# A change to a kernel

A Trainium2 kernel in raw Bass. Each change is traced through the code before it is run; then its result is given, and at the end why.

## The inputs

From the reference program:

~~~python
kernel_name = 'mk_metaformer_d2_conv_nhwc512_r4_b62b75'
~~~

The reference program's inputs, by name, type and shape:

~~~text
x: float32 [2, 16, 64, 128]
L0_conv_pos_bias: float32 [8, 64, 7]
L0_conv_W_qkv: float32 [128, 384]
L0_conv_W_out: float32 [128, 128]
L0_ffn_gate_w: float32 [8, 128]
L0_ffn_gate_b: float32 [8]
L0_ffn_sw1: float32 [2, 512, 128]
L0_ffn_sb1: float32 [2, 512]
L0_ffn_sw2: float32 [2, 128, 512]
L0_ffn_sb2: float32 [2, 128]
L0_ffn_rw1: float32 [8, 512, 128]
L0_ffn_rb1: float32 [8, 512]
L0_ffn_rw2: float32 [8, 128, 512]
L0_ffn_rb2: float32 [8, 128]
L1_conv_mask: float32 [1, 16, 1, 64, 64]
L1_conv_Wq: float32 [128, 128]
L1_conv_bq: float32 [128]
L1_conv_Wk: float32 [128, 128]
L1_conv_bk: float32 [128]
L1_conv_Wv: float32 [128, 128]
L1_conv_bv: float32 [128]
L1_conv_Wp: float32 [128, 128]
L1_conv_bp: float32 [128]
L1_conv_pos_bias: float32 [8, 64, 64]
L1_ffn_gate_w: float32 [8, 128]
L1_ffn_base_w1: float32 [8, 256, 128]
L1_ffn_spline_w1: float32 [8, 256, 128, 8]
L1_ffn_scaler_w1: float32 [8, 256, 128]
L1_ffn_base_w2: float32 [8, 256, 128]
L1_ffn_spline_w2: float32 [8, 256, 128, 8]
L1_ffn_scaler_w2: float32 [8, 256, 128]
L1_ffn_base_w3: float32 [8, 128, 256]
L1_ffn_spline_w3: float32 [8, 128, 256, 8]
L1_ffn_scaler_w3: float32 [8, 128, 256]
~~~

## The kernel

This version passes the check below. Parts that the changes do not touch are left out, as marked.

~~~python
from contextlib import ExitStack
import concourse.bass as bass
import numpy as np
from concourse import mybir
F32 = mybir.dt.float32
U32 = mybir.dt.uint32
I32 = mybir.dt.int32
ACT = mybir.ActivationFunctionType
ALU = mybir.AluOpType
X = mybir.AxisListType.X
P = 128
TOKENS = 2048
TILES = TOKENS // P
GROUP = 4
TURNS = TILES // GROUP
HEADS = 8
DK = 16
PAIRS = HEADS // 2
BLK = 64
NEIGH = 3
FAR = -1.0e30
WINDOWS = 16
EXPERTS = 8
# ... lines 24 to 30 left out
FEAT = BASES + 1
# ... lines 32 to 36 left out
CHOICES = 2
SLOT_TILES = CHOICES * TOKENS // P + EXPERTS - 1
SLOTS = SLOT_TILES * P
KNOTS_PER_UNIT = 2.5
# ... lines 41 to 47 stand in the diff
C_LANE = C_TILE + SLOT_TILES
C_END = C_LANE + 1
class Count:
    def __init__(self, sem, per_turn, credit=0):
        self.sem, self.per_turn, self.credit = sem, per_turn, credit
    def give_credit(self, eng):
# ... lines 54 to 59 stand in the diff
    def after(self, ins):
        ins.then_inc(self.sem, 1)
        self.done += 1
        self.eng.wait_ge(self.sem, self.turn * self.per_turn + self.done if self.per_turn else self.done)
def layer_norm_stats(sb, sem, tag, x_sb, eps):
    stats = sb(f"{tag}_stats", [P, TILES, 6])
    moments = sb(f"{tag}_moments", [P, TILES, 2])
    dev = sb(f"{tag}_dev", [P, TILES])
    rstd = sb(f"{tag}_rstd", [P, TILES])
    s_stats, s_mom, s_dev, s_rstd = (sem(f"{tag}_{n}") for n in ("s_stats", "s_mom", "s_dev", "s_rstd"))
    def vector(eng):
        for t in range(TILES):
            eng.bn_stats(stats[:, t, :], x_sb[:, t, :]).then_inc(s_stats, 1)
        for t in range(TILES):
            eng.wait_ge(s_stats, t + 1)
            eng.bn_aggr(moments[:, t, :], stats[:, t, :]).then_inc(s_mom, 1)
        eng.wait_ge(s_mom, TILES)
        eng.tensor_scalar(dev[:, :], moments[:, :, 1], eps, None, ALU.add).then_inc(s_mom, 1)
        eng.wait_ge(s_dev, 1)
        eng.reciprocal(rstd[:, :], dev[:, :]).then_inc(s_rstd, 1)
        eng.wait_ge(s_rstd, 1)
    def scalar(eng):
# ... lines 82 to 329 stand in the diff
    level = sb(f"{tag}_level", shape)
    rank = sb(f"{tag}_rank", [P, TILES, EXPERTS])
    other = scores.unsqueeze(2).to_broadcast(shape)
    own = scores.unsqueeze(3).to_broadcast(shape)
    first = earlier.rearrange("p (a b) -> p a b", b=EXPERTS).unsqueeze(1).to_broadcast(shape)
    eng.tensor_tensor(above[:, :, :, :], other, own, ALU.is_gt)
    chain.after(eng.tensor_tensor(level[:, :, :, :], other, own, ALU.is_equal))
    chain.after(eng.tensor_tensor(level[:, :, :, :], level[:, :, :, :], first, ALU.mult))
# ... lines 338 to 344 stand in the diff
            return own.enter_context(nc.sbuf_tensor(f"f0_{name}", shape, dt))
        def ps(name, shape):
            return own.enter_context(nc.psum_tensor(f"f0_{name}", shape, F32))
        def sem(name):
            return ctx.enter_context(nc.semaphore(f"f0_{name}"))
        ALL = EXPERTS + SHARED
        moments, rstd, stats_vector, stats_scalar = layer_norm_stats(sb, sem, "ln", x_sb, 1e-5)
        xn = sb("xn", [P, TILES, P])
        nT = sb("nT", [P, TILES, P])
        gate = sb("gate", [P, 2 * EXPERTS])
        b2 = sb("b2", [ALL, P])
        probs = sb("probs", [P, TILES, EXPERTS])
        top = sb("top", [P, TILES])
        mix = sb("mix", [P, TILES, ALL])
# ... lines 359 to 367 left out
        STEPS = 2 * TURNS
        s_small = sem("s_small")
        s_w = [Count(sem(f"s_w{i}"), 16) for i in range(2)]
        normed = sem("normed")
        turned = sem("turned")
        turned_out = sem("turned_out")
# ... lines 374 to 376 left out
        mixed = sem("mixed")
# ... lines 378 to 381 left out
        up = Count(sem("up"), STEPS * CH0)
        acted = Count(sem("acted"), STEPS * CH0, credit=4)
        down = Count(sem("down"), STEPS, credit=TURNS + 1)
        added = Count(sem("added"), STEPS * GROUP, credit=2 * GROUP)
        cols = Count(sem("cols"), 2)
        s_chain = sem("chain")
        with nc.Block() as block:
            @block.sync
# ... lines 390 to 395 stand in the diff
                        eng.dma_start(wt[a][:, :], d["experts0"][bass.ds(2 * i + a, 1), :, :])\
                           .then_inc(s_w[a].sem, 16)
            @block.tensor
            def _(eng):
                acted.give_credit(eng)
                added.give_credit(eng)
                eng.wait_ge(s_small, 32)
                for g in range(TURNS):
                    if g >= 1:
                        eng.wait_ge(turned_out, g)
                    for t in range(GROUP):
                        eng.wait_ge(normed, g * GROUP + t + 1)
                        mm = eng.transpose(ps_t[:, t, :], xn[:, g * GROUP + t, :], ident)
                    mm.then_inc(turned, 1)
                eng.wait_ge(turned_out, TURNS)
                for t in range(TILES):
                    mm = eng.matmul(ps_g[:, t, :], nT[:, t, :], gate[:, 0:EXPERTS], start=True, stop=True)
                mm.then_inc(gated, 1)
                eng.wait_ge(mixed, 1)
                for g in range(TURNS):
# ... lines 416 to 419 left out
                    mm.then_inc(mixT_mm, 1)
# ... lines 421 to 536 left out
    gate = sem("gate")
# ... lines 538 to 542 left out
        shape = [P, PAIRS, 2, BLK]
# ... lines 544 to 574 left out
def route(nc, ctx, x_sb, consts, d, slots_dram, place, lots, shares):
    ident = consts[:, C_ID:C_ID + P]
    with ExitStack() as own:
        def sb(name, shape, dt=F32):
            return own.enter_context(nc.sbuf_tensor(f"rt_{name}", shape, dt))
        def ps(name, shape):
            return own.enter_context(nc.psum_tensor(f"rt_{name}", shape, F32))
        def sem(name):
            return ctx.enter_context(nc.semaphore(f"rt_{name}"))
        moments, rstd, stats_vector, stats_scalar = layer_norm_stats(sb, sem, "ln", x_sb, 1e-5)
        wide = [P, TILES, EXPERTS]
        xn = sb("xn", [P, TILES, P])
        nT = sb("nT", [P, TILES, P])
        gate = sb("gate", [P, EXPERTS])
# ... lines 589 to 594 left out
        total = sb("total", wide)
# ... lines 596 to 598 left out
        before = sb("before", [P, EXPERTS, EXPERTS])
# ... lines 600 to 607 left out
        normed = sem("normed")
        turned = sem("turned")
        turned_out = sem("turned_out")
# ... lines 611 to 613 left out
        s_gap = sem("s_gap")
# ... lines 615 to 617 left out
        s_chain = sem("chain")
        with nc.Block() as block:
# ... lines 620 to 651 left out
            def _(eng):
# ... lines 653 to 693 left out
                for k in range(CHOICES):
                    chain.after(eng.tensor_tensor(picked[:, :, :], choice[k][:, :, :], base[:, :, :], ALU.mult))
                    chain.after(eng.tensor_reduce(total[:, :, k], picked[:, :, :], X, ALU.add))
                    eng.tensor_copy(place[k][:, :], total[:, :, k]).then_inc(placed, 1)
                shape = [P, SLOT_TILES, EXPERTS]
                chain.after(eng.tensor_tensor(begun[:, :, :], start[:, :].unsqueeze(1).to_broadcast(shape),
                                              starts.unsqueeze(2).to_broadcast(shape), ALU.is_le))
                chain.after(eng.tensor_reduce(owner[:, :], begun[:, :, :], X, ALU.add))
                chain.after(eng.tensor_scalar(owner[:, :], owner[:, :], float(P), consts[:, C_LANE:C_LANE + 1],
                                              ALU.mult, ALU.add))
                chain.after(eng.tensor_scalar(lots[:, :], owner[:, :], -float(P), None, ALU.add))
                eng.wait_ge(s_exp, 1)
                chain.after(eng.tensor_scalar(value[0][:, :], value[1][:, :], 1.0, None, ALU.add))
                chain.after(eng.reciprocal(shares[0][:, :], value[0][:, :]))
                chain.after(eng.tensor_tensor(shares[1][:, :], value[1][:, :], shares[0][:, :], ALU.mult))
            @block.gpsimd
            def _(eng):
                eng.wait_ge(placed, CHOICES)
                for k in range(CHOICES):
                    for t in range(TILES):
                        eng.indirect_dma_start(
# ... lines 715 to 728 stand in the diff
    def give_credit(self, eng):
        for s in self.sems:
            eng.sem_inc(s, self.credit)
    def of(self, n):
        return self.sems[n % 2]
    def wait(self, eng, turn, n):
        eng.wait_ge(self.sems[n % 2], turn * 16 + (16 * (n // 2 + 1) + self.credit))
def spline_experts(nc, ctx, ident, slots_dram, y_dram, w12_dram, w3_dram, lots):
    with ExitStack() as own:
        def sb(name, shape, dt=F32):
            return own.enter_context(nc.sbuf_tensor(f"kan_{name}", shape, dt))
        def ps(name, shape):
            return own.enter_context(nc.psum_tensor(f"kan_{name}", shape, F32))
        def sem(name):
            return ctx.enter_context(nc.semaphore(f"kan_{name}"))
        def pair(name, credit=0):
            return ArrivalCount(sem(name + "0"), sem(name + "1"), credit)
# ... lines 746 to 755 left out
            def __init__(self, tag, n, ahead):
                self.t = [sb(f"{tag}t{i}", [P, BASES, n]) for i in range(ahead)] * (3 - ahead)
                self.f = [sb(f"{tag}f{i}", [P, BASES, n]) for i in range(ahead)] * (3 - ahead)
                self.s = [sb(f"{tag}s{i}", [P, n]) for i in range(2)]
                self.near = sb(tag + "near", [P, BASES, n])
                self.far = sb(tag + "far", [P, BASES, n])
                self.turned = TileCount(sem(tag + "turned"))
                self.dist = TileCount(sem(tag + "dist"))
                self.near_square = TileCount(sem(tag + "near_square"))
                self.far_square = TileCount(sem(tag + "far_square"))
                self.near_cube = TileCount(sem(tag + "near_cube"))
                self.far_cube = TileCount(sem(tag + "far_cube"))
                self.near_part = TileCount(sem(tag + "near_part"))
                self.silu = TileCount(sem(tag + "silu"))
                self.ready = TileCount(sem(tag + "ready"))
                self.used = TileCount(sem(tag + "used"))
        px, ph = Part("x", P, 2), Part("h", FF1, 1)
        ps_x = [ps(f"ps_x{i}", [P, P]) for i in range(2)]
# ... lines 774 to 779 left out
        gate = sem("gate")
# ... lines 781 to 798 left out
        with nc.Block() as block:
# ... lines 800 to 846 left out
                def step(turn, n):
                    fetch_x(turn, n + 4)
                    fetch12(turn, n + 2)
                    fetch3(turn, n + 1)
                    store(turn, n - 1)
# ... lines 852 to 856 left out
            def _(eng):
# ... lines 858 to 860 left out
                def turn_x(turn, n):
                    if exists(turn, n):
                        in_x.wait(eng, turn, n)
                        px.silu.wait(eng, turn, n - 2)
                        px.dist.wait(eng, turn, n - 2)
                        eng.transpose(ps_x[n % 2][:, :], slot_x[n % 2][:, :], ident).then_inc(px.turned.sem, 1)
                def layers12(turn, n):
                    if exists(turn, n):
# ... lines 869 to 877 left out
                        mm.then_inc(px.used.sem, 1)
                def turn_h(turn, n):
                    h_ok.wait(eng, turn, n)
                    u_ok.wait(eng, turn, n - 1)
                    ph.silu.wait(eng, turn, n - 1)
                    for k in range(CH1):
                        mm = eng.transpose(ps_ht[:, k, :], h[:, k * P:(k + 1) * P], ident)
                    mm.then_inc(ph.turned.sem, 1)
                def layer3(turn, n):
                    if exists(turn, n):
# ... lines 888 to 891 left out
                        for k in range(CH1):
                            for c in range(FEAT):
                                cols = slice(k * P, (k + 1) * P)
                                lhs = ph.f[n % 2][:, c, cols] if c < BASES else ph.s[n % 2][:, cols]
                                at = (k * FEAT + c) * P
                                mm = eng.matmul(ps_y[:, :], lhs, w3[n % 2][:, at:at + P],
                                                start=(k + c == 0), stop=(k == CH1 - 1 and c == BASES))
                        mm.then_inc(ph.used.sem, 1)
                turn_x(0, 0)
                turn_x(0, 1)
                layers12(0, 0)
# ... lines 903 to 910 stand in the diff
            @block.scalar
            def _(eng):
                px.near_cube.give_credit(eng)
# ... lines 914 to 922 left out
                def distances_x(turn, n):
                    if exists(turn, n):
                        px.turned.wait(eng, turn, n)
# ... lines 926 to 930 left out
                        ins.then_inc(px.dist.sem, 1)
                def silu_x(turn, n):
                    if exists(turn, n):
                        px.turned.wait(eng, turn, n)
                        px.used.wait(eng, turn, n - 2)
                        eng.activation(px.s[n % 2][:, :], ps_x[n % 2][:, :], ACT.Silu).then_inc(px.silu.sem, 1)
# ... lines 937 to 973 left out
                def step(turn, n):
                    half(turn, n)
                    take_h(turn, n)
                    near_part(px, turn, n + 2)
                    distances_x(turn, n + 3)
                    near_square(ph, turn, n)
                    far_square(ph, turn, n)
                    store(turn, n - 1)
                    near_part(ph, turn, n)
                    silu_x(turn, n + 2)
                    near_square(px, turn, n + 3)
                    far_square(px, turn, n + 3)
# ... lines 986 to 1036 left out
                def step(turn, n):
                    product(turn, n)
                    near_cube(px, turn, n + 2)
                    distances_h(turn, n)
                    far_cube(px, turn, n + 2)
                    bases(px, turn, n + 2, 2)
                    near_cube(ph, turn, n)
                    far_cube(ph, turn, n)
                    bases(ph, turn, n, 1)
                tiles(eng, step)
def combine(nc, ctx, x_sb, y_dram, place, shares, out):
    with ExitStack() as own:
        y = [own.enter_context(nc.sbuf_tensor(f"y{k}", [P, TILES, P], F32)) for k in range(CHOICES)]
        fetched = [ctx.enter_context(nc.semaphore(f"fetched{g}")) for g in range(TURNS)]
        added = ctx.enter_context(nc.semaphore("y_added"))
        stored = ctx.enter_context(nc.semaphore("stored"))
        out_v = out.rearrange("(t p) c -> p t c", p=P)
        with nc.Block() as block:
# ... lines 1055 to 1063 left out
            def _(eng):
                for t in range(TILES):
                    if t % GROUP == 0:
                        eng.wait_ge(fetched[t // GROUP], 16 * CHOICES * GROUP)
                    for k in range(CHOICES):
                        if k:
                            eng.wait_ge(added, CHOICES * t + k)
                        eng.scalar_tensor_tensor(x_sb[:, t, :], y[k][:, t, :], shares[k][:, t:t + 1],
                                                 x_sb[:, t, :], ALU.mult, ALU.add).then_inc(added, 1)
            @block.sync
            def _(eng):
                for g in range(TURNS):
                    at = slice(g * GROUP, (g + 1) * GROUP)
                    eng.wait_ge(added, CHOICES * GROUP * (g + 1))
                    eng.dma_start(out_v[:, at, :], x_sb[:, at, :]).then_inc(stored, 16)
                eng.wait_ge(stored, 16 * TURNS)
def build(nc, d, out, stop=9):
    with ExitStack() as ctx:
        def sb(name, shape, dt=F32):
            return ctx.enter_context(nc.sbuf_tensor(name, shape, dt))
        def sem(name):
            return ctx.enter_context(nc.semaphore(name))
# ... lines 1086 to 1097 stand in the diff
            filled = sem("filled")
            def load0(eng):
                eng.dma_start(x_sb[:, :, :], d["x"].rearrange("(t p) c -> p t c", p=P)).then_inc(s_x, 16)
                eng.dma_start(consts[:, :], d["consts"]).then_inc(s_c, 16)
                eng.dma_start(w0_sb[:, :], d["w0"]).then_inc(s_w0, 16)
                eng.dma_start(bias0[:, :, :], d["bias0"]).then_inc(s_w0, 16)
                eng.dma_start(pads0[:, :, :], d["pads0"]).then_inc(s_w0, 16)
            def arrived0(eng):
                eng.wait_ge(s_x, 16)
                eng.wait_ge(s_c, 16)
                eng.wait_ge(s_w0, 48)
            def fill0(eng, logits):
# ... lines 1110 to 1117 stand in the diff
        slots_dram = nc.dram_tensor("slots_dram", (SLOTS, P), F32).ap()
        y_dram = nc.dram_tensor("y_dram", (SLOTS, P), F32).ap()
        window_bias = sb("window_bias", [P, WINDOWS // 2, HEADS, BLK])
        place = [sb(f"place{k}", [P, TILES], U32) for k in range(CHOICES)]
        shares = [sb(f"shares{k}", [P, TILES]) for k in range(CHOICES)]
        lots = sb("lots", [P, SLOT_TILES], U32)
# ... lines 1124 to 1130 stand in the diff
            zero = own.enter_context(nc.sbuf_tensor("zero", [P, SLOT_TILES * P], F32))
            s_w1 = sem("s_w1")
            s_zero = sem("s_zero")
            s_cleared = sem("s_cleared")
            def load1(eng):
# ... lines 1136 to 1140 left out
            def arrived1(eng):
                eng.wait_ge(s_w1, 32)
            def fill1(eng, logits):
                eng.memset(zero[:, :], 0.0).then_inc(s_zero, 1)
# ... lines 1145 to 1152 stand in the diff
def constants():
# ... lines 1154 to 1160 stand in the diff
    c[:, C_EARLIER:C_TILE] = (e[None, :] < e[:, None]).reshape(1, -1)
    c[:, C_TILE:C_LANE] = np.arange(SLOT_TILES) * P
    c[:, C_LANE] = lane
    return c
def layouts(i):
    a = {k: np.asarray(v) for k, v in i.items()}
    f = np.float32
    d = {"x": a["x"].reshape(TOKENS, P), "consts": constants()}
    wqkv = a["L0_conv_W_qkv"]
    d["w0"] = np.concatenate([wqkv, a["L0_conv_W_out"]], 1)
    keys = np.full((HEADS, BLK, BLK + 2 * NEIGH), FAR, f)
    for s in range(BLK):
        keys[:, s, s:s + 2 * NEIGH + 1] = a["L0_conv_pos_bias"][:, s, :]
    rows = keys.reshape(PAIRS, 2 * BLK, -1).transpose(1, 0, 2)
    rows = np.repeat(rows, 2, 1)
# ... lines 1176 to 1214 left out
~~~

## The check

Each version is built for the chip and then run in the instruction-level simulator with its race detector on. The run must end, and the outputs must be finite and agree with the reference within bounds. A version can fail by a data race, a semaphore race, a deadlock, NaN or inf, wrong values, a read of memory that it has not written, or a refusal by the build. The simulator fills memory that was never written with NaN and refuses most reads of bytes that still belong to an earlier tile.

## Change 1, to the kernel above

~~~diff
--- before.py
+++ after.py
@@ -41,7 +41,8 @@
 FIRST_CENTRE = -3.5
 C_ID = 0
 C_HEAD = C_ID + P
-C_UPPER = C_HEAD + HEADS
+C_HALF = C_HEAD + HEADS
+C_UPPER = C_HALF + 2
 C_ONES = C_UPPER + P
 C_EARLIER = C_ONES + P
 C_TILE = C_EARLIER + EXPERTS * EXPERTS
@@ -54,6 +55,14 @@
         eng.sem_inc(self.sem, self.credit)
     def wait(self, eng, turn, n):
         eng.wait_ge(self.sem, turn * self.per_turn + (self.credit + n))
+class TileCount:
+    def __init__(self, sem, times=1, unroll=2, before=2):
+        self.sem, self.times, self.unroll = sem, times, unroll
+        self.credit = before * times
+    def give_credit(self, eng):
+        eng.sem_inc(self.sem, self.credit)
+    def wait(self, eng, turn, n):
+        eng.wait_ge(self.sem, turn * (self.unroll * self.times) + ((n + 1) * self.times + self.credit))
 class Chain:
     def __init__(self, eng, sem, turn=0, per_turn=0, done=0):
         self.eng, self.sem, self.turn, self.per_turn, self.done = eng, sem, turn, per_turn, done
@@ -82,248 +91,296 @@
         eng.wait_ge(s_mom, TILES + 1)
         eng.activation(dev[:, :], dev[:, :], ACT.Sqrt).then_inc(s_dev, 1)
     return moments, rstd, vector, scalar
-def attention(nc, ctx, tag, x_sb, ident, head_cols, load, arrived, keys, bias_of, fill, w, eps):
+def attention(nc, sem, tag, x_sb, consts, load, arrived, keys, bias_of, fill, w, eps):
+    LAG = 4
+    V_BUFFERS = LAG
+    ident = consts[:, C_ID:C_ID + P]
+    head_scales = consts[:, C_HEAD:C_HEAD + HEADS]
+    half_of = [consts[:, C_HALF + i:C_HALF + i + 1] for i in range(2)]
     bq, bk, bv, bp = w.get("bq"), w.get("bk"), w.get("bv"), w.get("bp")
     with ExitStack() as own:
         def sb(name, shape, dt=F32):
             return own.enter_context(nc.sbuf_tensor(f"{tag}_{name}", shape, dt))
+        def two(name, shape):
+            return [sb(f"{name}{i}", shape) for i in range(2)]
         def ps(name, shape):
             return own.enter_context(nc.psum_tensor(f"{tag}_{name}", shape, F32))
-        def sem(name):
-            return ctx.enter_context(nc.semaphore(f"{tag}_{name}"))
         moments, rstd, stats_vector, stats_scalar = layer_norm_stats(sb, sem, "ln", x_sb, eps)
-        xn = sb("xn", [P, GROUP, P])
-        xnT = sb("xnT", [P, GROUP * P])
-        qT = sb("qT", [P, GROUP * P])
-        kT = sb("kT", [P, GROUP * P])
-        v = sb("v", [P, GROUP, P])
-        q_heads = sb("q_heads", [P, 2 * GROUP, HEADS, BLK])
-        logits = [sb(f"logits{i}", [P, HEADS, keys]) for i in range(2)]
-        probs = [sb(f"probs{i}", [P, HEADS, keys]) for i in range(2)]
-        weights = [sb(f"weights{i}", [P, HEADS, BLK]) for i in range(2)]
-        probsT = [sb(f"probsT{i}", [P, PAIRS, P]) for i in range(2)]
-        top = sb("top", [P, 2, HEADS])
-        total = sb("total", [P, 2, HEADS])
-        z = sb("z", [P, GROUP, P])
-        zT = sb("zT", [P, GROUP * P])
-        res = sb("res", [P, GROUP, P])
-        ps_T = ps("ps_T", [P, GROUP, P])
-        ps_qk = ps("ps_qk", [P, GROUP * P])
-        ps_v = ps("ps_v", [P, GROUP, P])
+        xn = two("xn", [P, P])
+        xnT = two("xnT", [P, P])
+        qT = two("qT", [P, P])
+        kT = two("kT", [P, P])
+        v = [sb(f"v{i}", [P, P]) for i in range(V_BUFFERS)]
+        q_heads = two("q_heads", [P, 2, HEADS, BLK])
+        logits = two("logits", [P, HEADS, keys])
+        probs = two("probs", [P, HEADS, keys])
+        weights = two("weights", [P, HEADS, BLK])
+        probsT = two("probsT", [P, PAIRS, P])
+        top = two("top", [P, HEADS])
+        total = two("total", [P, HEADS])
+        zT = two("zT", [P, P])
+        ps_x = ps("ps_x", [P, P])
+        ps_out = ps("ps_out", [P, 1, P])
+        ps_qkv = ps("ps_qkv", [P, 3, P])
         ps_S = [ps(f"ps_S{i}", [P, HEADS, BLK]) for i in range(2)]
         ps_P = ps("ps_P", [P, PAIRS, P])
-        ps_Z = [ps(f"ps_Z{i}", [P, GROUP, P]) for i in range(2)]
-        normed = Count(sem("normed"), GROUP)
-        turned = Count(sem("turned"), 2, credit=2)
-        turned_out = Count(sem("turned_out"), 2, credit=2)
-        proj = Count(sem("proj"), 3, credit=3)
-        q_out = Count(sem("q_out"), 1, credit=1)
-        k_out = Count(sem("k_out"), 1, credit=1)
-        v_out = Count(sem("v_out"), 1)
-        heads = Count(sem("heads"), 1, credit=1)
-        scored = Count(sem("scored"), GROUP)
-        biased = Count(sem("biased"), GROUP, credit=2)
-        shifted = Count(sem("shifted"), GROUP, credit=2)
-        exped = Count(sem("exped"), GROUP)
-        inv = Count(sem("inv"), GROUP)
-        norm_p = Count(sem("norm_p"), GROUP, credit=2)
-        probs_turned = Count(sem("probs_turned"), GROUP, credit=2)
-        probsT_out = Count(sem("probsT_out"), GROUP, credit=1)
-        mixed = Count(sem("mixed"), GROUP, credit=2)
-        z_out = Count(sem("z_out"), 2, credit=2)
-        out_done = Count(sem("out_done"), 1)
-        added = Count(sem("added"), 1, credit=1)
-        s_chain = sem("chain")
+        ps_Z = [ps(f"ps_Z{b}", [P, P]) for b in range(2)]
+        def tile_count(name):
+            return TileCount(sem(name), unroll=LAG, before=LAG)
+        normed = tile_count("normed")
+        turned = tile_count("turned")
+        xnT_ok = tile_count("xnT_ok")
+        proj = tile_count("proj")
+        q_ok = tile_count("q_ok")
+        k_ok = tile_count("k_ok")
+        v_ok = tile_count("v_ok")
+        heads_ok = tile_count("heads_ok")
+        scored = tile_count("scored")
+        biased = tile_count("biased")
+        topped = tile_count("topped")
+        shifted = tile_count("shifted")
+        exped = tile_count("exped")
+        summed = tile_count("summed")
+        inv = tile_count("inv")
+        norm_p = tile_count("norm_p")
+        probs_turned = tile_count("probs_turned")
+        probsT_ok = tile_count("probsT_ok")
+        mixed = tile_count("mixed")
+        z_half = tile_count("z_half")
+        z_ok = tile_count("z_ok")
+        out_done = tile_count("out_done")
+        based = tile_count("based")
+        added = tile_count("added")
         gate = sem("gate")
-        CHAIN = 2 * GROUP + (bp is not None)
+        s_gap = sem("gap")
+        assert TILES % LAG == 0
+        def steps(eng, step):
+            for n in range(LAG):
+                step(0, n)
+            with eng.Fori(0, TILES // LAG - 1) as i:
+                for n in range(LAG, 2 * LAG):
+                    step(i, n)
+            for n in range(LAG, 2 * LAG):
+                step(TILES // LAG - 1, n)
+        def stage(work):
+            def run(turn, n):
+                if not isinstance(turn, int) or 0 <= LAG * turn + n < TILES:
+                    work(turn, n)
+            return run
+        def tile(turn, n):
+            return bass.ds(LAG * turn + n, 1)
         with nc.Block() as block:
             @block.sync
             def _(eng):
                 load(eng)
             @block.tensor
             def _(eng):
-                turned_out.give_credit(eng)
-                q_out.give_credit(eng)
-                k_out.give_credit(eng)
-                biased.give_credit(eng)
-                probsT_out.give_credit(eng)
-                z_out.give_credit(eng)
-                added.give_credit(eng)
+                for c in (xnT_ok, q_ok, k_ok, v_ok, biased, probsT_ok, z_ok, added):
+                    c.give_credit(eng)
                 arrived(eng)
-                def score(g, t):
-                    biased.wait(eng, g, t - 1)
+                @stage
+                def turn_x(turn, n):
+                    normed.wait(eng, turn, n)
+                    xnT_ok.wait(eng, turn, n - 1)
+                    eng.transpose(ps_x[:, :], xn[n % 2][:, :], ident).then_inc(turned.sem, 1)
+                @stage
+                def project(turn, n):
+                    xnT_ok.wait(eng, turn, n)
+                    for c in (q_ok, k_ok, v_ok):
+                        c.wait(eng, turn, n - 1)
+                    x, to = xnT[n % 2][:, :], ps_qkv
+                    eng.matmul(to[:, 0, :], w["wq"], x, start=True, stop=True)
+                    eng.matmul(to[:, 1, :], w["wk"], x, start=True, stop=True)
+                    eng.matmul(to[:, 2, :], x, w["wv"], start=True, stop=True).then_inc(proj.sem, 1)
+                @stage
+                def score(turn, n):
+                    heads_ok.wait(eng, turn, n)
+                    k_ok.wait(eng, turn, n)
+                    biased.wait(eng, turn, n - 2)
                     for hp in range(PAIRS):
                         for b in range(2):
-                            at = (2 * t + b) * BLK
-                            mm = eng.matmul(ps_S[t % 2][:, 2 * hp + b, :],
-                                            q_heads[:, 2 * t + b, 2 * hp:2 * hp + 2, :],
-                                            kT[:, at:at + BLK], start=True, stop=True)
+                            mm = eng.matmul(ps_S[n % 2][:, 2 * hp + b, :],
+                                            q_heads[n % 2][:, b, 2 * hp:2 * hp + 2, :],
+                                            kT[n % 2][:, b * BLK:(b + 1) * BLK], start=True, stop=True)
                     mm.then_inc(scored.sem, 1)
-                def turn_probs(g, t):
-                    norm_p.wait(eng, g, t + 1)
-                    probsT_out.wait(eng, g, t)
+                @stage
+                def turn_probs(turn, n):
+                    norm_p.wait(eng, turn, n)
+                    probsT_ok.wait(eng, turn, n - 1)
                     for hp in range(PAIRS):
-                        mm = eng.transpose(ps_P[:, hp, :],
-                                           weights[t % 2][:, 2 * hp:2 * hp + 2, :], ident)
+                        mm = eng.transpose(ps_P[:, hp, :], weights[n % 2][:, 2 * hp:2 * hp + 2, :], ident)
                     mm.then_inc(probs_turned.sem, 1)
-                def mix(g, t):
-                    probsT_out.wait(eng, g, t + 1)
+                @stage
+                def mix(turn, n):
+                    probsT_ok.wait(eng, turn, n)
+                    v_ok.wait(eng, turn, n)
+                    z_ok.wait(eng, turn, n - 1)
                     eng.sem_inc(gate, 1)
-                    for h in range(HEADS):
-                        for b in range(2):
-                            rows = slice(b * BLK, (b + 1) * BLK)
-                            cols = slice((h % 2) * BLK, (h % 2 + 1) * BLK)
-                            mm = eng.matmul(ps_Z[b][rows, t, h * DK:(h + 1) * DK],
-                                            probsT[t % 2][rows, h // 2, cols],
-                                            v[rows, t, h * DK:(h + 1) * DK], start=True, stop=True)
+                    for b in range(2):
+                        rows = slice(b * BLK, (b + 1) * BLK)
+                        for hp in range(PAIRS):
+                            cols = slice(2 * DK * hp, 2 * DK * (hp + 1))
+                            mm = eng.matmul(ps_Z[b][cols, :], v[n % V_BUFFERS][rows, cols],
+                                            probsT[n % 2][rows, hp, :], start=True, stop=True)
                     mm.then_inc(mixed.sem, 1)
-                with eng.Fori(0, TURNS) as g:
-                    turned_out.wait(eng, g, 0)
-                    for t in range(GROUP):
-                        normed.wait(eng, g, t + 1)
-                        mm = eng.transpose(ps_T[:, t, :], xn[:, t, :], ident)
-                    mm.then_inc(turned.sem, 1)
-                    turned_out.wait(eng, g, 1)
-                    k_out.wait(eng, g, 0)
-                    eng.matmul(ps_qk[:, :], w["wq"], xnT[:, :], start=True, stop=True).then_inc(proj.sem, 1)
-                    added.wait(eng, g, 0)
-                    for t in range(GROUP):
-                        mm = eng.matmul(ps_v[:, t, :], xnT[:, t * P:(t + 1) * P], w["wv"], start=True, stop=True)
-                    mm.then_inc(proj.sem, 1)
-                    q_out.wait(eng, g, 1)
-                    eng.matmul(ps_qk[:, :], w["wk"], xnT[:, :], start=True, stop=True).then_inc(proj.sem, 1)
-                    heads.wait(eng, g, 1)
-                    k_out.wait(eng, g, 1)
-                    for s in range(GROUP + 2):
-                        if s < GROUP:
-                            score(g, s)
-                        if 0 <= s - 1 < GROUP:
-                            turn_probs(g, s - 1)
-                        if s - 2 == 0:
-                            v_out.wait(eng, g, 1)
-                            z_out.wait(eng, g, 0)
-                        if 0 <= s - 2 < GROUP:
-                            mix(g, s - 2)
-                    z_out.wait(eng, g, 2)
-                    for t in range(GROUP):
-                        mm = eng.transpose(ps_T[:, t, :], z[:, t, :], ident)
-                    mm.then_inc(turned.sem, 1)
-                    turned_out.wait(eng, g, 2)
-                    for t in range(GROUP):
-                        mm = eng.matmul(ps_v[:, t, :], zT[:, t * P:(t + 1) * P], w["wo"], start=True, stop=True)
-                    mm.then_inc(out_done.sem, 1)
+                @stage
+                def project_out(turn, n):
+                    z_ok.wait(eng, turn, n)
+                    added.wait(eng, turn, n - 1)
+                    eng.matmul(ps_out[:, 0, :], zT[n % 2][:, :], w["wo"], start=True, stop=True)\
+                       .then_inc(out_done.sem, 1)
+                def step(turn, n):
+                    mix(turn, n - 4)
+                    score(turn, n - 2)
+                    project(turn, n - 1)
+                    turn_x(turn, n)
+                    project_out(turn, n - 4)
+                    turn_probs(turn, n - 3)
+                steps(eng, step)
             @block.scalar
             def _(eng):
-                turned.give_credit(eng)
-                norm_p.give_credit(eng)
-                heads.give_credit(eng)
-                probs_turned.give_credit(eng)
-                mixed.give_credit(eng)
+                for c in (turned, proj, heads_ok, scored, mixed, probs_turned, shifted):
+                    c.give_credit(eng)
                 arrived(eng)
                 stats_scalar(eng)
                 eng.preload_act_table(ACT.Exp)
-                def expo(g, t):
-                    shifted.wait(eng, g, t + 1)
-                    eng.activation(probs[t % 2][:, :, :], probs[t % 2][:, :, :], ACT.Exp)\
-                       .then_inc(exped.sem, 1)
-                def copy_probsT(g, t):
-                    probs_turned.wait(eng, g, t + 1)
-                    mixed.wait(eng, g, t - 1)
-                    eng.activation(probsT[t % 2][:, :, :], ps_P[:, :, :], ACT.Copy)\
-                       .then_inc(probsT_out.sem, 1)
-                with eng.Fori(0, TURNS) as g:
-                    turned.wait(eng, g, 1)
-                    proj.wait(eng, g, 0)
-                    eng.activation(xnT[:, :], ps_T[:, :, :], ACT.Copy).then_inc(turned_out.sem, 1)
-                    proj.wait(eng, g, 1)
-                    heads.wait(eng, g, 0)
+                @stage
+                def copy_x(turn, n):
+                    turned.wait(eng, turn, n)
+                    proj.wait(eng, turn, n - 2)
+                    eng.activation(xnT[n % 2][:, :], ps_x[:, :], ACT.Copy).then_inc(xnT_ok.sem, 1)
+                @stage
+                def copy_qkv(turn, n):
+                    proj.wait(eng, turn, n)
+                    heads_ok.wait(eng, turn, n - 2)
                     if bq is not None:
-                        eng.activation(qT[:, :], ps_qk[:, :], ACT.Identity, bias=bq).then_inc(q_out.sem, 1)
+                        eng.activation(qT[n % 2][:, :], ps_qkv[:, 0, :], ACT.Identity, bias=bq)\
+                           .then_inc(q_ok.sem, 1)
                     else:
-                        eng.activation(qT[:, :], ps_qk[:, :], ACT.Copy).then_inc(q_out.sem, 1)
-                    proj.wait(eng, g, 3)
+                        eng.activation(qT[n % 2][:, :], ps_qkv[:, 0, :], ACT.Copy).then_inc(q_ok.sem, 1)
+                    scored.wait(eng, turn, n - 2)
                     if bk is not None:
-                        eng.activation(kT[:, :], ps_qk[:, :], ACT.Identity, bias=bk).then_inc(k_out.sem, 1)
+                        eng.activation(kT[n % 2][:, :], ps_qkv[:, 1, :], ACT.Identity, bias=bk)\
+                           .then_inc(k_ok.sem, 1)
                     else:
-                        eng.activation(kT[:, :], ps_qk[:, :], ACT.Copy).then_inc(k_out.sem, 1)
-                    for s in range(GROUP + 1):
-                        if s < GROUP:
-                            expo(g, s)
-                        if 0 <= s - 1 < GROUP:
-                            copy_probsT(g, s - 1)
-                    mixed.wait(eng, g, GROUP)
-                    for b in range(2):
-                        rows = slice(b * BLK, (b + 1) * BLK)
-                        eng.activation(z[rows, :, :], ps_Z[b][rows, :, :], ACT.Copy).then_inc(z_out.sem, 1)
-                    turned.wait(eng, g, 2)
-                    eng.activation(zT[:, :], ps_T[:, :, :], ACT.Copy).then_inc(turned_out.sem, 1)
+                        eng.activation(kT[n % 2][:, :], ps_qkv[:, 1, :], ACT.Copy).then_inc(k_ok.sem, 1)
+                    if bv is None:
+                        mixed.wait(eng, turn, n - V_BUFFERS)
+                        eng.activation(v[n % V_BUFFERS][:, :], ps_qkv[:, 2, :], ACT.Copy).then_inc(v_ok.sem, 1)
+                @stage
+                def exponentials(turn, n):
+                    shifted.wait(eng, turn, n)
+                    eng.activation(probs[n % 2][:, :, :], probs[n % 2][:, :, :], ACT.Exp).then_inc(exped.sem, 1)
+                @stage
+                def copy_probs(turn, n):
+                    probs_turned.wait(eng, turn, n)
+                    mixed.wait(eng, turn, n - 2)
+                    eng.activation(probsT[n % 2][:, :, :], ps_P[:, :, :], ACT.Copy).then_inc(probsT_ok.sem, 1)
+                def step(turn, n):
+                    copy_qkv(turn, n - 1)
+                    copy_x(turn, n)
+                    copy_probs(turn, n - 3)
+                    exponentials(turn, n - 2)
+                steps(eng, step)
             @block.gpsimd
             def _(eng):
-                with eng.Fori(0, TURNS) as g:
-                    for t in range(GROUP):
-                        inv.wait(eng, g, t + 1)
-                        probs_turned.wait(eng, g, t - 1)
-                        eng.tensor_tensor(weights[t % 2][:, :, :], probs[t % 2][:, :, 0:BLK],
-                                          total[:, t % 2, :].unsqueeze(2).to_broadcast([P, HEADS, BLK]),
-                                          ALU.mult).then_inc(norm_p.sem, 1)
+                arrived(eng)
+                @stage
+                def spread_heads(turn, n):
+                    q_ok.wait(eng, turn, n)
+                    scored.wait(eng, turn, n - 2)
+                    shape = [P, 2, HEADS, BLK]
+                    eng.tensor_tensor(q_heads[n % 2][:, :, :, :],
+                                      qT[n % 2][:, :].rearrange("p (b i) -> p b i", b=2).unsqueeze(2).to_broadcast(shape),
+                                      head_scales.unsqueeze(1).unsqueeze(3).to_broadcast(shape), ALU.mult)\
+                       .then_inc(heads_ok.sem, 1)
+                @stage
+                def normalise(turn, n):
+                    inv.wait(eng, turn, n)
+                    probs_turned.wait(eng, turn, n - 2)
+                    eng.tensor_tensor(weights[n % 2][:, :, :], probs[n % 2][:, :, 0:BLK],
+                                      total[n % 2][:, :].unsqueeze(2).to_broadcast([P, HEADS, BLK]), ALU.mult)\
+                       .then_inc(norm_p.sem, 1)
+                @stage
+                def add_bp(turn, n):
+                    normed.wait(eng, turn, n)
+                    eng.sem_inc(gate, 1)
+                    eng.tensor_tensor(x_sb[:, tile(turn, n), :], x_sb[:, tile(turn, n), :], bp.unsqueeze(1), ALU.add)\
+                       .then_inc(based.sem, 1)
+                def step(turn, n):
+                    normalise(turn, n - 3)
+                    spread_heads(turn, n - 1)
+                    if bp is not None:
+                        add_bp(turn, n)
+                steps(eng, step)
             @block.vector
             def _(eng):
-                proj.give_credit(eng)
-                shifted.give_credit(eng)
+                for c in (normed, topped, summed, exped, inv, norm_p, out_done, z_half, based):
+                    c.give_credit(eng)
                 arrived(eng)
                 stats_vector(eng)
                 fill(eng, logits)
-                with eng.Fori(0, TURNS) as g:
-                    chain = Chain(eng, s_chain, g, CHAIN)
-                    turned.wait(eng, g, 0)
-                    for t in range(GROUP):
-                        at = bass.ds(g * GROUP + t, 1)
-                        eng.tensor_scalar(xn[:, t, :], x_sb[:, at, :],
-                                          moments[:, at, 0], rstd[:, at], ALU.subtract, ALU.mult)\
-                           .then_inc(normed.sem, 1)
-                    q_out.wait(eng, g, 1)
-                    for h in range(HEADS):
-                        ins = eng.tensor_scalar(q_heads[:, :, h, :], qT[:, :].rearrange("p (b i) -> p b i", i=BLK),
-                                                head_cols[:, h:h + 1],
-                                                float(DK) ** -0.5, ALU.mult, ALU.mult)
-                    ins.then_inc(heads.sem, 1)
-                    proj.wait(eng, g, 2)
+                @stage
+                def norm(turn, n):
+                    turned.wait(eng, turn, n - 2)
+                    at = tile(turn, n)
+                    eng.tensor_scalar(xn[n % 2][:, :], x_sb[:, at, :], moments[:, at, 0], rstd[:, at],
+                                      ALU.subtract, ALU.mult).then_inc(normed.sem, 1)
+                @stage
+                def copy_v(turn, n):
+                    proj.wait(eng, turn, n)
+                    mixed.wait(eng, turn, n - V_BUFFERS)
+                    eng.tensor_tensor(v[n % V_BUFFERS][:, :], ps_qkv[:, 2, :], bv, ALU.add).then_inc(v_ok.sem, 1)
+                @stage
+                def shift(turn, n):
+                    scored.wait(eng, turn, n)
+                    shifted.wait(eng, turn, n - 2)
+                    eng.tensor_tensor(logits[n % 2][:, :, 0:BLK], ps_S[n % 2][:, :, :], bias_of(turn, n), ALU.add)\
+                       .then_inc(biased.sem, 1)
+                    biased.wait(eng, turn, n)
+                    eng.tensor_reduce(top[n % 2][:, :], logits[n % 2][:, :, :], X, ALU.max).then_inc(topped.sem, 1)
+                    topped.wait(eng, turn, n)
+                    norm_p.wait(eng, turn, n - 2)
+                    eng.tensor_tensor(probs[n % 2][:, :, :], logits[n % 2][:, :, :],
+                                      top[n % 2][:, :].unsqueeze(2).to_broadcast([P, HEADS, keys]), ALU.subtract)\
+                       .then_inc(shifted.sem, 1)
+                @stage
+                def row_sums(turn, n):
+                    exped.wait(eng, turn, n)
+                    eng.tensor_reduce(total[n % 2][:, :], probs[n % 2][:, :, :], X, ALU.add).then_inc(summed.sem, 1)
+                    summed.wait(eng, turn, n)
+                    eng.reciprocal(total[n % 2][:, :], total[n % 2][:, :]).then_inc(inv.sem, 1)
+                @stage
+                def join_heads(turn, n):
+                    mixed.wait(eng, turn, n)
+                    out_done.wait(eng, turn, n - 2)
+                    z = [zT[n % 2][:, b * BLK:(b + 1) * BLK] for b in range(2)]
+                    for b in range(2):
+                        ins = eng.tensor_scalar(z[b], ps_Z[b][:, 0:BLK], half_of[0], None, ALU.mult)
+                    ins.then_inc(z_half.sem, 1)
+                    z_half.wait(eng, turn, n)
+                    for b in range(2):
+                        ins = eng.scalar_tensor_tensor(z[b], ps_Z[b][:, BLK:], half_of[1], z[b],
+                                                       ALU.mult, ALU.add)
+                    ins.then_inc(z_ok.sem, 1)
+                @stage
+                def add_out(turn, n):
+                    out_done.wait(eng, turn, n)
+                    if bp is not None:
+                        based.wait(eng, turn, n)
+                    at = tile(turn, n)
+                    eng.tensor_tensor(x_sb[:, at, :], x_sb[:, at, :], ps_out[:, :, :], ALU.add)\
+                       .then_inc(added.sem, 1)
+                def step(turn, n):
+                    row_sums(turn, n - 3)
+                    norm(turn, n)
+                    join_heads(turn, n - 4)
+                    shift(turn, n - 2)
                     if bv is not None:
-                        eng.tensor_tensor(v[:, :, :], ps_v[:, :, :],
-                                          bv.unsqueeze(1).to_broadcast([P, GROUP, P]), ALU.add)\
-                           .then_inc(v_out.sem, 1)
-                    else:
-                        eng.tensor_copy(v[:, :, :], ps_v[:, :, :]).then_inc(v_out.sem, 1)
-                    def shift(t):
-                        scored.wait(eng, g, t + 1)
-                        shifted.wait(eng, g, t - 1)
-                        eng.tensor_tensor(logits[t % 2][:, :, 0:BLK], ps_S[t % 2][:, :, :], bias_of(g, t), ALU.add)\
-                           .then_inc(biased.sem, 1)
-                        biased.wait(eng, g, t + 1)
-                        chain.after(eng.tensor_reduce(top[:, t % 2, :], logits[t % 2][:, :, :], X, ALU.max))
-                        norm_p.wait(eng, g, t - 1)
-                        eng.tensor_tensor(probs[t % 2][:, :, :], logits[t % 2][:, :, :],
-                                          top[:, t % 2, :].unsqueeze(2).to_broadcast([P, HEADS, keys]),
-                                          ALU.subtract).then_inc(shifted.sem, 1)
-                    def row_sums(t):
-                        exped.wait(eng, g, t + 1)
-                        chain.after(eng.tensor_reduce(total[:, t % 2, :], probs[t % 2][:, :, :], X, ALU.add))
-                        eng.reciprocal(total[:, t % 2, :], total[:, t % 2, :]).then_inc(inv.sem, 1)
-                    for s in range(GROUP + 1):
-                        if s < GROUP:
-                            shift(s)
-                        if 0 <= s - 1 < GROUP:
-                            row_sums(s - 1)
-                    out_done.wait(eng, g, 1)
-                    at = bass.ds(g * GROUP, GROUP)
-                    src = ps_v[:, :, :]
-                    if bp is not None:
-                        chain.after(eng.tensor_tensor(res[:, :, :], ps_v[:, :, :],
-                                                      bp.unsqueeze(1).to_broadcast([P, GROUP, P]), ALU.add))
-                        src = res[:, :, :]
-                    eng.tensor_tensor(x_sb[:, at, :], x_sb[:, at, :], src, ALU.add).then_inc(added.sem, 1)
-                    assert chain.done == CHAIN
-                added.wait(eng, TURNS, 0)
+                        copy_v(turn, n - 1)
+                    add_out(turn, n - 4)
+                steps(eng, step)
+                added.wait(eng, TILES // LAG - 1, LAG - 1)
 def rank_experts(eng, chain, sb, scores, earlier, tag):
     shape = [P, TILES, EXPERTS, EXPERTS]
     above = sb(f"{tag}_above", shape)
@@ -338,7 +395,7 @@
     chain.after(eng.tensor_tensor(above[:, :, :, :], above[:, :, :, :], level[:, :, :, :], ALU.add))
     chain.after(eng.tensor_reduce(rank[:, :, :], above[:, :, :, :], X, ALU.add))
     return rank
-def gelu_experts(nc, ctx, x_sb, consts, d, pool_work):
+def gelu_experts(nc, ctx, x_sb, consts, d, pool_work, to_clear):
     ident = consts[:, C_ID:C_ID + P]
     with ExitStack() as own:
         def sb(name, shape, dt=F32):
@@ -390,6 +447,8 @@
             def _(eng):
                 eng.dma_start(gate[:, :], d["gate0"]).then_inc(s_small, 16)
                 eng.dma_start(b2[:, :], d["b2"]).then_inc(s_small, 16)
+                for s in to_clear:
+                    eng.sem_clear(s)
                 with eng.Fori(0, HALF) as i:
                     for a in range(2):
                         down.wait(eng, i, (a - 1) * TURNS)
@@ -715,14 +774,6 @@
                             out=slots_dram, out_offset=bass.IndirectOffsetOnAxis(ap=place[k][:, t:t + 1], axis=0),
                             in_=xn[:, t, :], in_offset=None).then_inc(scattered, 16)
                 eng.wait_ge(scattered, 16 * CHOICES * TILES)
-class TileCount:
-    def __init__(self, sem, times=1):
-        self.sem, self.times = sem, times
-        self.credit = 2 * times
-    def give_credit(self, eng):
-        eng.sem_inc(self.sem, self.credit)
-    def wait(self, eng, turn, n):
-        eng.wait_ge(self.sem, turn * (2 * self.times) + ((n + 1) * self.times + self.credit))
 class ArrivalCount:
     def __init__(self, even, odd, credit=0):
         self.sems, self.credit = (even, odd), credit
@@ -903,8 +954,8 @@
                 turn_x(0, 2)
                 def step(turn, n):
                     turn_x(turn, n + 3)
+                    turn_h(turn, n)
                     layer3(turn, n - 1)
-                    turn_h(turn, n)
                     layers12(turn, n + 1)
                 tiles(eng, step)
                 layer3(LOOP, AFTER)
@@ -1086,12 +1137,15 @@
         x_sb = sb("x_sb", [P, TILES, P])
         consts = sb("consts", [P, C_END])
         ident = consts[:, C_ID:C_ID + P]
-        head_cols = consts[:, C_HEAD:C_HEAD + HEADS]
         w0_sb = sb("w0_sb", [P, 4 * P])
         s_x = sem("s_x")
         s_c = sem("s_c")
         s_w0 = sem("s_w0")
-        s_out = sem("s_out")
+        attention_sems = {}
+        def attention_sem(name):
+            if name not in attention_sems:
+                attention_sems[name] = sem(f"att_{name}")
+            return attention_sems[name]
         with ExitStack() as own:
             bias0 = own.enter_context(nc.sbuf_tensor("bias0", [P, HEADS, BLK], F32))
             pads0 = own.enter_context(nc.sbuf_tensor("pads0", [P, HEADS, 2 * NEIGH], F32))
@@ -1110,8 +1164,8 @@
                 for lg in logits:
                     eng.tensor_copy(lg[:, :, BLK:BLK + 2 * NEIGH], pads0[:, :, :]).then_inc(filled, 1)
                 eng.wait_ge(filled, 2)
-            attention(nc, ctx, "a0", x_sb, ident, head_cols, load0, arrived0, BLK + 2 * NEIGH,
-                      lambda g, t: bias0[:, :, :], fill0,
+            attention(nc, attention_sem, "a0", x_sb, consts, load0, arrived0, BLK + 2 * NEIGH,
+                      lambda turn, n: bias0[:, :, :], fill0,
                       {n: w0_sb[:, i * P:(i + 1) * P] for i, n in enumerate(("wq", "wk", "wv", "wo"))}, 1e-6)
         w12_dram = nc.dram_tensor("w12_dram", (EXPERTS * P, W12), F32).ap()
         w3_dram = nc.dram_tensor("w3_dram", (EXPERTS * P, W3), F32).ap()
@@ -1124,7 +1178,7 @@
         with ExitStack() as own:
             work = spline_weights(nc, lambda name, shape: own.enter_context(nc.sbuf_tensor(f"sw_{name}", shape, F32)),
                                   lambda name: sem(f"sw_{name}"), d, w12_dram, w3_dram, window_bias)
-            gelu_experts(nc, ctx, x_sb, consts, d, work)
+            gelu_experts(nc, ctx, x_sb, consts, d, work, attention_sems.values())
         with ExitStack() as own:
             w1_sb = own.enter_context(nc.sbuf_tensor("w1_sb", [P, 4 * P + 2], F32))
             rows1 = own.enter_context(nc.sbuf_tensor("rows1", [P, 2 * P], F32))
@@ -1145,8 +1199,9 @@
             w = {n: w1_sb[:, i * P:(i + 1) * P] for i, n in enumerate(("wq", "wk", "wv", "wo"))}
             w |= {"bq": w1_sb[:, 4 * P:4 * P + 1], "bk": w1_sb[:, 4 * P + 1:4 * P + 2],
                   "bv": rows1[:, 0:P], "bp": rows1[:, P:]}
-            attention(nc, ctx, "a1", x_sb, ident, head_cols, load1, arrived1, BLK,
-                      lambda g, t: window_bias[:, bass.ds((g % 2) * GROUP + t, 1), :, :], fill1, w, 1e-6)
+            attention(nc, attention_sem, "a1", x_sb, consts, load1, arrived1, BLK,
+                      lambda turn, n: window_bias[:, bass.ds((turn * GROUP + n) % (WINDOWS // 2), 1), :, :],
+                      fill1, w, 1e-6)
         route(nc, ctx, x_sb, consts, d, slots_dram, place, lots, shares)
         spline_experts(nc, ctx, ident, slots_dram, y_dram, w12_dram, w3_dram, lots)
         combine(nc, ctx, x_sb, y_dram, place, shares, out)
@@ -1154,7 +1209,8 @@
     c = np.zeros((P, C_END), np.float32)
     lane = np.arange(P)
     c[:, C_ID:C_ID + P] = np.eye(P)
-    c[lane, C_HEAD + lane // DK] = 1.0
+    c[lane, C_HEAD + lane // DK] = DK ** -0.5
+    c[lane, C_HALF + lane // DK % 2] = 1.0
     c[:, C_UPPER:C_UPPER + P] = lane[:, None] < lane[None, :]
     c[:, C_ONES:C_ONES + P] = 1.0
     e = np.arange(EXPERTS)
~~~

### Trace

1. Hunks in order.
   - Constants: `C_HALF` inserts two columns, so `C_UPPER` and later offsets move by 2.
   - `TileCount` moves up and gains `unroll` and `before`.
   - `attention` is rewritten as a per-tile pipeline with LAG 4, double SBUF buffers, four `v` buffers, and PSUM tensors `ps_x, ps_out, ps_qkv, ps_S0/1, ps_P, ps_Z0/1`.
   - `gelu_experts` clears semaphores on sync.
   - In the spline tensor step, `turn_h(n)` now precedes `layer3(n-1)`.
   - `build` shares attention semaphores between a0 and a1, and the bias index becomes `(turn * GROUP + n) % 8`.
   - `constants` fills the scale and the half masks.

2. Are the constants consistent? `C_HALF = C_HEAD + 8` and `C_UPPER = C_HALF + 2`; the array has width `C_END`. Lane l sets head column l//16 to 0.25 and half column (l//16)%2 to 1. The scale 0.25 was formerly `float(DK) ** -0.5` in the instruction. Default `TileCount` gives 2 × times credit and 2 × times per turn, as before.

3. Loop coverage. The prologue runs n=0..3, turn 0. `Fori(0, 3)` with n=4..7 gives tiles 4..15. The tail is turn 3, n=4..7, tiles 16..19, filtered by `0 <= LAG * turn + n < TILES`. For lag 4: prologue none, i=0 tiles 0..3, i=2 tiles 8..11, tail 12..15. For lag 3: tile 0 at n=3, i=0 tiles 1..4, i=2 up to 12, tail 13..15 with 16 dropped. For lag 0: 0..3, 4..15, tail none. Each tile runs once, and n%2 and n%4 agree with the tile, since a turn is 4.

4. Thresholds. A wait is 4·turn+n+5, credit 4. Tile 0 needs 5, tile 7 (i=1, n=3) needs 12, tile 15 needs 20. The last `added.wait(3, 3)` is 20 = 4+16. The lowest waits are `n-2` at tile 0, value 3, and `mixed` n-4, value 1; all are covered by credit.

5. Can a wait be met by the wrong increments? `turned` has its credit from scalar and is waited on by vector `norm`. Tile 0 needs 3 and no transpose can run before it, so only the credit meets it. `probs_turned` and `scored` on gpsimd are alike: at value 3 no tensor increment is possible without scalar's earlier work, which follows its credits. `shifted` on vector at tile 0 needs 3 and vector itself is the producer. `q_ok`'s tensor credit precedes `proj`, which precedes scalar's copy. `based`'s vector credit precedes `normed`, which add_bp waits for. No mixed meeting appears.

6. Deadlock, step n. Tensor `mix(n-4)` needs `probsT_ok(n-4)` from scalar step n-1. `score(n-2)` needs heads and k from step n-1. `project(n-1)` needs `xnT_ok(n-1)` from step n-1 and `v_ok(n-2)` from vector or scalar step n-1. `turn_x(n)` needs vector `norm(n)`, behind `row_sums(n-3)`, whose exp ran in scalar step n-1. `project_out(n-4)` needs `join_heads(n-4)`, which needs `mix(n-4)`, already issued. `turn_probs(n-3)` needs gpsimd `normalise(n-3)`, fed by `row_sums(n-3)`. Vector `shift(n-2)` and `copy_v(n-1)` need tensor work placed before `turn_probs`. Every edge points backwards or to earlier work in the same step, so no cycle.

7. SBUF reuse. `total[n%2]` is rewritten at n after `exped(n)`, which follows `shifted(n)`, which follows `norm_p.wait(n - 2)`; gpsimd's read is done. The same chain covers `probs`. `logits` and `top` wait `shifted(n-2)`. `weights` waits `probs_turned(n-2)`, `qT` waits `heads_ok(n-2)`, `kT` and `q_heads` wait `scored(n-2)`, `xnT` waits `proj(n-2)`, `xn` waits `turned(n-2)`. `v` has four slots with `mixed(n-4)`. `zT` waits `out_done(n-2)`.

8. PSUM space and reuse. With one bank each: 1+1+1+2+1+2 = 8, exactly the eight banks. Is every small tensor in its own bank? The printed spline code likewise declares `[P, P]` tensors in a double buffer, but the allocator's padding is not printed. Writers are gated: `ps_x` by `xnT_ok(n-1)`, `ps_qkv` by q, k and v of n-1, `ps_P` by `probsT_ok(n-1)`, `ps_Z` by `z_ok(n-1)`, `ps_out` by `added(n-1)`, `ps_S` by `biased(n-2)`.

9. Do two engines read one bank? In a1, `bv` is set, so vector reads `ps_qkv[:, 2, :]` in `copy_v` after `proj(n)`. Scalar reads `ps_qkv[:, 0, :]` and `[:, 1, :]` after the same `proj(n)`. Nothing orders the two. The Trainium skill's PSUM page says different engines reading one bank × quadrant together collide on silicon, reads against reads included. The bytes are disjoint and both are reads, so no ordinary memory race exists. Whether the detector raises a read/read bank conflict is not shown by any line. This stays open as the chief risk.

10. Algebra of mix. `v[rows, cols]` is 64 tokens × 32 channels and `probsT[rows, hp, :]` is 64 keys × (parity, query). The output lands on channels 32hp..32hp+31, columns 128. Channel parity 0 wants columns 0:64 and parity 1 wants 64:128, which is what `half_of[0]` and `half_of[1]` select. `zT` is channel × token, so `zT.T @ wo` gives token rows. Output partitions start at 0/32/64/96, with 32 each. The two row tiles write separate banks `ps_Z[0]` and `ps_Z[1]`, which avoids the row-tile collision of the PSUM page.

11. Join. The first pass writes both halves of `zT`; `z_half.wait` holds the second pass. `scalar_tensor_tensor` has one PSUM tensor, one SBUF tensor and a [P,1] scalar, so at most one PSUM input. Gpsimd operands `qT`, `head_scales`, `probs`, `total`, `x_sb` and `bp` are all SBUF, and gpsimd calls `arrived`.

12. `add_bp` writes x_sb tile n after `normed(n)`; `add_out` waits `based(n)`. Stats over all tiles precede norm on vector. The shapes [P,1,P] match.

13. Shared semaphores. a0 creates every name, including `gate`, `gap` and the `ln` set, before `attention_sems.values()` is taken. The clear sits in the gelu block, between two block ends, and a1 restarts from zero with new credits. The memory scopes already rest on the same block separation.

14. Bias index: (4·turn+n)%8 equals the former (g%2)*4+t. Turn 2, n=3 gives 3. SBUF use falls, as `q_heads` goes from 16 to 8 KiB.

15. Spline reorder. `turn_h(n)` waits `h_ok(n)`, `u_ok(n-1)` and `ph.silu(n-1)`. Scalar's `store(n-1)` comes after `half` and `take_h` in its step, so `layer3(n-1)` is not needed for h(n) by the printed order. With one `ph.f` buffer, `bases(ph, n)` must wait on `ph.used(n-1)`; that line is left out. Nothing printed breaks.

16. Weighing. Values, thresholds, buffers and order all close. The riskiest new access is the concurrent scalar and vector read of bank `ps_qkv` in a1. No line orders it; only its being read against read on disjoint columns speaks for it, and writes are closed by `for c in (q_ok, k_ok, v_ok)`. The forecast is a pass, with a bank-conflict report as the main alternative.

Verdict before the run: it passes the check (chance of passing: 62 in 100).

### Result

The version failed with a data race.

~~~text
PsumBankConflict: PSUM bank conflict (core 0): DVE READ(a1_ps_qkv) and the earlier Activation READ(a1_ps_qkv) both use PSUM bank 2, partitions 0-31, and nothing orders them: the earlier instruction is Activation instruction #270 and engine DVE is only synchronized with Activation instructions through #269.
Prior Instruction I-2414 : ACT Activation wait:S[att_heads_ok]>=3 out=[dt.float32@a1_qT0_set:[[128, 128], [1, 128]]] in=[dt.float32@a1_ps_qkv_set:[[384, 128], [1, 128]], dt.float32@w1_sb_set+512:[[514, 128], [1, 1]], 1, 0] func=ActivationFunctionType.Identity  update:S[att_q_ok]++1
Current Instruction I-2738 : DVE TensorTensor wait:S[att_mixed]>=1 out=[dt.float32@a1_v0_set:[[128, 128], [1, 128]]] in=[dt.float32@a1_ps_qkv_set+256:[[384, 128], [1, 128]], dt.float32@rows1_set:[[256, 128], [1, 128]]] op=AluOpType.add  update:S[att_v_ok]++1
~~~

## Trying a fix

Step 9 found this fault. DVE instruction I-2738 is `copy_v`'s read of `a1_ps_qkv`; the unordered Activation #270, I-2414, is the `qT` copy, both in PSUM bank 2. The repair needs `copy_v` to follow the `kT` copy too; all eight banks being taken, `k_ok.wait` supplies that.

~~~diff
--- before.py
+++ after.py
@@ -330,4 +330,5 @@
                 def copy_v(turn, n):
                     proj.wait(eng, turn, n)
+                    k_ok.wait(eng, turn, n)
                     mixed.wait(eng, turn, n - V_BUFFERS)
                     eng.tensor_tensor(v[n % V_BUFFERS][:, :], ps_qkv[:, 2, :], bv, ALU.add).then_inc(v_ok.sem, 1)
~~~

For tile n `k_ok` reaches its count only after scalar's `qT` and `kT` copies, and `project(n+1)` waits for `v_ok(n)`, so both sides of the bank are ordered. Tensor's credit precedes `proj`, so the count is not mixed. The `kT` copy needs `scored(n-2)` and `heads_ok(n-2)`, both from earlier steps, so no cycle arises. The remaining risk is a fault later in `a1` or in the reordered spline step, which the first run never reached. Chance of passing: 80 in 100.

The patched version passed the check.

The run confirms the forecast: with `k_ok.wait` in `copy_v` the bank conflict is gone, and a1, the spline reorder and the rest pass, though not on a chip. The patch cures the fault. It gives up the overlap of DVE's read of `ps_qkv` with both Activation copies of a tile, which is the overlap that the rule forbids. Where `bv` is set, a `v_ok` wait before those copies would be another place to mend; that version was not run.

## Why change 1 failed

Two engines must not access one PSUM bank × quadrant at once, reads against reads included; the PSUM page of the Trainium skill states it. Before the change, Activation read `ps_qk` and DVE read `ps_v`, two tensors of 2048 bytes per partition, each a full bank. A chip would be harmed where the reads overlap: the page records `PSUM_COLLISION`, status 1004 and mostly wrong data for colliding readers. This kernel on a chip is not run.

The trace in hindsight. Step 9 found the exact pair and wrote "Nothing orders the two", then left it open because "Whether the detector raises a read/read bank conflict is not shown by any line". The printed check indeed does not name bank conflicts, but the result counts this one as a data race, and the PSUM page that step 9 cited makes no exception for two reads or for disjoint columns. "The bytes are disjoint and both are reads" therefore carried no weight.

Step 16 repeated it, saying the reads spoke for the access. Its "Values, thresholds, buffers and order all close" was false of the order, since this pair was open. It also named `for c in (q_ok, k_ok, v_ok)` as closing the writes; that line holds back the next matmul and does not order the two readers of one tile against each other. In the patched version it still does that work, and `k_ok.wait` adds the order between the readers.

In a0 `bv` is `None`, so Activation makes all three copies and the pair does not arise.

To carry over. When a change packs several matmul outputs into one PSUM bank, list every engine that reads or writes the bank. Require an order between the accesses of each two engines that touch the same 32-partition quadrant of it, even for reads of disjoint columns.
